# A change to a kernel

A Trainium2 kernel in Tile. Each change is traced through the code before it is run; then its result is given, and at the end why.

## The inputs

From the reference program:

~~~python
kernel_name = 'mk_adj_preln_d2_adj_256_8f8e17'
def setup_inputs(seed: int = 0):
    np.random.seed(seed)
    _w = jnp.asarray
    def _rec_inputs():
        import jax
        import jax.numpy as jnp
        _gk = jax.random.key(seed)
        x = -0.0005207 + 1.001 * jax.random.normal(jax.random.fold_in(_gk, 1), (8, 2048, 256), jnp.float32)
        _w = (1.0 + jnp.arange(2048, dtype=jnp.float32)) ** -0.5
        _w = _w / _w.mean()
        _pij = jnp.clip(0.0078125 * _w[:, None] * _w[None, :], 0.0, 1.0)
        _a = jax.random.uniform(jax.random.fold_in(_gk, 2), (2048, 2048)) < _pij
        adj = _a.astype(jnp.int32)
        return x, adj
    x, adj = _rec_inputs()
    def _L0_gnn_setup():
        import jax, jax.numpy as jnp
        import numpy as np
        import math
        CHUNK = 256
        NUM_HEADS = 4
        EPS = 1e-05
        key = jax.random.key(seed)
        ks = jax.random.split(key, 12)
        B, N, F = (4, 2048, 256)
        x = jax.random.normal(ks[0], (B, N, F), dtype=jnp.float32)
        adj_matrix = jax.random.randint(ks[1], (N, N), 0, 2, dtype=jnp.int32)
        s = 1.0 / math.sqrt(F)
        Wq = jax.random.normal(ks[2], (F, F), dtype=jnp.float32) * s
        bq = jnp.zeros((F,), dtype=jnp.float32)
        Wk = jax.random.normal(ks[3], (F, F), dtype=jnp.float32) * s
        bk = jnp.zeros((F,), dtype=jnp.float32)
        Wv = jax.random.normal(ks[4], (F, F), dtype=jnp.float32) * s
        bv = jnp.zeros((F,), dtype=jnp.float32)
        Wo = jax.random.normal(ks[5], (F, F), dtype=jnp.float32) * s
        bo = jnp.zeros((F,), dtype=jnp.float32)
        gamma = jnp.ones((F,), dtype=jnp.float32)
        beta = jnp.zeros((F,), dtype=jnp.float32)
        return {'x': x, 'adj_matrix': adj_matrix, 'Wq': Wq, 'bq': bq, 'Wk': Wk, 'bk': bk, 'Wv': Wv, 'bv': bv, 'Wo': Wo, 'bo': bo, 'gamma': gamma, 'beta': beta}
    _L0_gnn_all = _L0_gnn_setup()
    _L0_gnn_in = {k: v for k, v in _L0_gnn_all.items() if k in ('Wq', 'bq', 'Wk', 'bk', 'Wv', 'bv', 'Wo', 'bo', 'gamma', 'beta', )}
    del _L0_gnn_all
    def _L1_gnn_setup():
        import jax, jax.numpy as jnp
        import numpy as np
        IN_F = 256
        OUT_F = 256
        ALPHA = 0.01
        NEG_INF = -1000000000.0
        key = jax.random.key(seed)
        k_inp, k_adj, k_W, k_a = jax.random.split(key, 4)
        inp = jax.random.normal(k_inp, (8, 2048, IN_F), dtype=jnp.float32)
        adj = jax.random.randint(k_adj, (2048, 2048), 0, 2, dtype=jnp.int32)
        gain = 1.414
        lim_W = gain * np.sqrt(6.0 / (IN_F + OUT_F))
        W = jax.random.uniform(k_W, (IN_F, OUT_F), minval=-lim_W, maxval=lim_W, dtype=jnp.float32)
        lim_a = gain * np.sqrt(6.0 / (2 * OUT_F + 1))
        a = jax.random.uniform(k_a, (2 * OUT_F, 1), minval=-lim_a, maxval=lim_a, dtype=jnp.float32)
        return {'inp': inp, 'adj': adj, 'W': W, 'a': a}
    _L1_gnn_all = _L1_gnn_setup()
    _L1_gnn_in = {k: v for k, v in _L1_gnn_all.items() if k in ('W', 'a', )}
    del _L1_gnn_all
    return {
        "x": x,
        "adj": adj,
        "L0_gnn_Wq": _L0_gnn_in["Wq"],
        "L0_gnn_bq": _L0_gnn_in["bq"],
        "L0_gnn_Wk": _L0_gnn_in["Wk"],
        "L0_gnn_bk": _L0_gnn_in["bk"],
        "L0_gnn_Wv": _L0_gnn_in["Wv"],
        "L0_gnn_bv": _L0_gnn_in["bv"],
        "L0_gnn_Wo": _L0_gnn_in["Wo"],
        "L0_gnn_bo": _L0_gnn_in["bo"],
        "L0_gnn_gamma": _L0_gnn_in["gamma"],
        "L0_gnn_beta": _L0_gnn_in["beta"],
        "L1_gnn_W": _L1_gnn_in["W"],
        "L1_gnn_a": _L1_gnn_in["a"],
    }
~~~

## The kernel

This version passes the check below. Parts that the changes do not touch are left out, as marked.

~~~python
from contextlib import ExitStack
import concourse.bass as bass
import concourse.tile as tile
from concourse import mybir
from concourse.masks import make_identity
from concourse._compat import with_exitstack
F32 = mybir.dt.float32
BF16 = mybir.dt.bfloat16
I32 = mybir.dt.int32
I8 = mybir.dt.int8
AF = mybir.ActivationFunctionType
ALU = mybir.AluOpType
AX = mybir.AxisListType
PSUM = bass.MemoryType.PSUM
P = 128
# ... lines 16 to 22 left out
def gnn_two_layers(
# ... lines 24 to 35 left out
    gamma: bass.AP,
    beta: bass.AP,
# ... lines 38 to 40 left out
):
    nc = tc.nc
    B, N, F = x.shape
    FC = F // P
    DH = F // HEADS
    Q = P // 4
    NP = HEADS // 2
    NT = N // P
    NB = 512
    TB = NB // P
    NNB = N // NB
# ... lines 52 to 54 left out
    assert F == 256 and DH == 64 and N % NB == 0 and KT == 2
    const = ctx.enter_context(tc.tile_pool(name="const", bufs=1))
    xpool = ctx.enter_context(tc.tile_pool(name="xpool", bufs=2))
    small = ctx.enter_context(tc.tile_pool(name="small", bufs=4))
    ps = ctx.enter_context(tc.tile_pool(name="ps", bufs=2, space=PSUM))
    def ps_s():
        return ps.tile([P, 2, 512], F32, tag="s", name="ps_s")
    def ps_n():
        return ps.tile([P, 512], F32, tag="n", name="ps_n")
    def ps_t():
        return ps.tile([P, 512], F32, tag="t", name="ps_t")
    turn_about = [False, 0]
    def ps_m():
        if turn_about[0]:
            turn_about[1] += 1
# ... lines 70 to 81 stand in the diff
    make_identity(nc, ident)
    ident_b = const.tile([P, P], BF16, name="ident_b")
    nc.vector.tensor_copy(ident_b, ident)
    eps = const.tile([P, 1], F32, name="eps")
    nc.gpsimd.memset(eps, EPS)
    negshift = const.tile([P, 1], F32, name="negshift")
    nc.gpsimd.memset(negshift, -SHIFT)
    ones = const.tile([P, Q], F32, name="ones")
    nc.gpsimd.memset(ones, 1.0)
    wqT = const.tile([P, FC, F], F32, name="wqT")
    wkT = const.tile([P, FC, F], F32, name="wkT")
    wvT = const.tile([P, FC, F], F32, name="wvT")
    woT = const.tile([P, FC, F], F32, name="woT")
    w1s = const.tile([P, FC, F + 2], F32, name="w1s")
    kept = ctx.enter_context(tc.tile_pool(name="kept", bufs=1, space=bass.MemoryType.DRAM))
    bound_d = [kept.tile([P, NT, NB], I8, name=f"bound_d{nb}") for nb in range(NNB)]
    bounds, bounds1 = {}, {}
# ... lines 99 to 104 left out
    def store_bounds(nb):
        nc.sync.dma_start(bound_d[nb], bounds[nb])
    lone = const.tile([P, NT], F32, name="lone")
    missing = const.tile([P, NT, 2], F32, name="missing")
    g = const.tile([P, NT, F + 1], F32, name="g")
    nc.gpsimd.memset(g[:, :, F:F + 1], 1.0)
    def row(src):
        return bass.AP(tensor=src.tensor, offset=src.offset, ap=[[0, P], [1, F]])
    def row_bcast(src, name):
        t = const.tile([P, F], F32, name=name)
        nc.sync.dma_start(t, row(src))
        return t
    def column(src, name):
        t = const.tile([P, FC], F32, name=name)
        nc.sync.dma_start(t, src.rearrange("(c p) -> p c", p=P))
        return t
    def load_x(b, nb, tag, bufs):
        t = xpool.tile([P, TB, F], F32, tag=tag, name=tag, bufs=bufs)
        nc.sync.dma_start(t, x[b, nb * NB:(nb + 1) * NB, :].rearrange("(t p) f -> p t f", p=P))
        return t
    def hn_tile(name="hn"):
        return work.tile([P, 2, F], F32, tag="hn", name=name, bufs=5)
    def first(piece):
        piece.kind = "first"
        return piece
    def pe(piece):
        piece.kind = "pe"
        return piece
# ... lines 133 to 136 left out
    def load_output_weight(w):
        raw = hn_tile("raw")
        for c in range(FC):
# ... lines 140 to 145 left out
    def turn_weight(raw, wT):
        pt = ps_m()
        for di in range(FC):
            for do in range(FC):
                k = di * FC + do
                nc.tensor.transpose(pt[:, k * P:(k + 1) * P], raw[:, do, di * P:(di + 1) * P], ident)
        nc.vector.tensor_copy(wT.rearrange("p c f -> p (c f)"), pt)
    HALF = N // 2
    def load_rows(t, half):
        rows = xpool.tile([P, HALF], I32, tag="x", name="rows", bufs=NNB)
        nc.sync.dma_start(rows, adj[t * P:(t + 1) * P, half * HALF:(half + 1) * HALF])
        return rows
    def missing_of(rows, t, half):
        z = work.tile([P, HALF], BF16, tag="hn", name="z", bufs=5)
        nc.vector.tensor_scalar(
            z, rows, 0.0, 0.0, op0=ALU.is_equal, op1=ALU.add, accum_out=missing[:, t, half:half + 1]
        )
        return z
    def turn_missing(z):
        pt = ps.tile([P, 8, P], BF16, tag="t", name="ps_z")
        for k in range(8):
            nc.tensor.transpose(pt[:, k, :], z[:, k * P:(k + 1) * P], ident_b)
        return pt
    def keep_bounds(pt, t, half):
        nc.scalar.activation(
            bounds[t // TB][:, half * 8:(half + 1) * 8, (t % TB) * P:(t % TB + 1) * P], pt, AF.Copy,
            scale=-2.0 * CLIP * SC, bias=CLIP * SC,
        )
    def find_lone():
        nc.vector.tensor_reduce(lone, missing, AX.X, ALU.add)
        nc.vector.tensor_scalar(lone, lone, float(N), None, op0=ALU.is_equal)
    def adjacency(nb):
        got = {}
        parts = [(nb * TB + i, half) for i in range(TB) for half in range(2)]
        def load(i):
            got[i] = load_rows(*parts[i])
        def find(i):
            got[i] = missing_of(got[i], *parts[i])
        def turn(i):
            got[i] = turn_missing(got[i])
        def keep(i):
# ... lines 187 to 198 stand in the diff
        return todo
    def norm_stats(t4, mv, tiles):
        for t in tiles:
            stats = small.tile([P, 6], F32, tag="stats", name="stats")
            nc.vector.bn_stats(stats, t4[:, t, :])
            nc.vector.bn_aggr(mv[:, t, :], stats)
    def norm_power(mv, rn):
        nc.scalar.activation(rn[:, 0, :], mv[:, :, 1], AF.Ln, bias=eps)
        nc.scalar.activation(rn[:, 0, :], rn[:, 0, :], AF.Exp, scale=-0.5)
    def norm_shift(mv, rn):
        nc.vector.scalar_tensor_tensor(
            rn[:, 1, :], mv[:, :, 0], -1.0, rn[:, 0, :], op0=ALU.mult, op1=ALU.mult
        )
    def norm_tiles(tag, bufs):
        mv = small.tile([P, TB, 2], F32, tag="mv", name="mv")
        rn = small.tile([P, 2, TB], F32, tag=tag, name=tag, bufs=bufs)
        return mv, rn
    def normed(t4, rn, t2):
        hn = hn_tile()
        for i in range(2):
            t = 2 * t2 + i
            nc.scalar.activation(
                hn[:, i, :], t4[:, t, :], AF.Relu, bias=rn[:, 1, t:t + 1], scale=rn[:, 0, t:t + 1]
            )
        return hn
    def transposed(hns, c):
        pt = ps_m()
        for t in range(TB):
            nc.tensor.transpose(pt[:, t * P:(t + 1) * P], hns[t // 2][:, t % 2, c * P:(c + 1) * P], ident)
        return pt
    class Projection:
# ... lines 230 to 236 stand in the diff
            if tiles[0] == 0:
                self.mv[nb], self.rn[nb] = norm_tiles("krn", 2 * NNB)
            norm_stats(self.x[nb], self.mv[nb], tiles)
        def power(self, nb):
            norm_power(self.mv[nb], self.rn[nb])
        def shift(self, nb):
            norm_shift(self.mv[nb], self.rn[nb])
        def norm(self, nb, t2):
            self.hns.setdefault(nb, []).append(normed(self.x[nb], self.rn[nb], t2))
        def turn(self, nb, c):
            self.put(nb, c)
            self.take(nb, c)
# ... lines 249 to 260 stand in the diff
        def qk(self, nb, part=None, bank=ps_m):
            cols = slice(nb * NB, (nb + 1) * NB)
            for i, (w, b_c, dst) in enumerate(((wqT, bq_c, self.q), (wkT, bk_c, self.k))):
                for do in range(FC) if part in (None, i) else ():
                    pp = bank()
                    for di in range(FC):
                        nc.tensor.matmul(
                            pp, w[:, di, do * P:(do + 1) * P], self.hT[nb][:, di, :],
                            start=di == 0, stop=di == FC - 1,
                        )
                    nc.scalar.activation(dst[do][:, cols], pp, AF.Identity, bias=b_c[:, do:do + 1])
        def values(self, nb):
            if self.v is None:
                self.v = work.tile([P, NT, F], F32, tag="v", name="v", bufs=1)
            for t2 in range(TB // 2):
                pp = ps_m()
                for i in range(2):
                    t = 2 * t2 + i
                    for di in range(FC):
                        nc.tensor.matmul(
                            pp[:, i * F:(i + 1) * F], self.hT[nb][:, di, t * P:(t + 1) * P], wvT[:, di, :],
                            start=di == 0, stop=di == FC - 1,
                        )
                t0 = nb * TB + 2 * t2
                nc.vector.tensor_tensor(
                    self.v[:, t0:t0 + 2, :], pp.rearrange("p (i f) -> p i f", i=2),
                    bv_r[:, None, :].to_broadcast([P, 2, F]), op=ALU.add,
                )
    SYNC = mybir.DependencyInfo(mybir.DependencyClass.Sync, mybir.DependencyReason.DATA)
    def fence(before, after):
        nop = nc.sync.nop()
        for x in before:
            tc.add_manual_dep(nop.ins, x.ins.name, SYNC, reason="both write one bank of PSUM")
        for x in after:
            tc.add_manual_dep(x.ins, nop.ins.name, SYNC, reason="both write one bank of PSUM")
    class Attention:
        STEPS = [(nb, j) for nb in range(NNB) for j in range(NCH)]
        ORDER = [(0, 1), (0, 0), (1, 1), (1, 0)]
        def __init__(self, proj):
            self.q, self.k, self.v = proj.q, proj.k, proj.v
            self.before, self.rest = {}, ()
            self.s, self.e, self.both, self.num, self.total, self.rz, self.prod, self.ctxT = ({} for _ in range(8))
        def logits(self, n, o, kt):
            nb, j = self.STEPS[n]
            p, i = self.ORDER[o]
            rows = slice(i * DH, (i + 1) * DH)
            if kt == 0:
                self.s[n, o] = ps_s()
# ... lines 309 to 314 left out
        def values(self, n, half, c, kt):
            nb, j = self.STEPS[n]
            rows = slice(half * DH, (half + 1) * DH)
            started = (n, c) in self.num
            if not started:
                self.num[n, c] = ps_n()
            made = []
            for h in range(HEADS):
                p, i = divmod(h, 2)
                at = h * DH + c * Q
                made.append(nc.tensor.matmul(
                    self.num[n, c][h * Q:(h + 1) * Q, :], self.v[rows, j * KT + kt, at:at + Q],
                    self.e[n, p][rows, i * KT + kt, :],
                    start=not started, stop=half == (1 if c else 0) and kt == KT - 1,
                ))
            return made
        def sums(self, n, half):
# ... lines 332 to 354 left out
        def add(self, n, p):
            self.both[n, p] = work.tile([P, 2, NB], F32, tag="both", name="both")
            e = self.e[n, p].rearrange("p (i k) q -> p k i q", k=KT)
            nc.gpsimd.tensor_tensor(self.both[n, p], e[:, 0], e[:, 1], op=ALU.add)
# ... lines 359 to 377 left out
        def begin(self, f, pieces=()):
            self.run(pieces, "first")
            if self.has(f - 3):
                made = {}
                for kt in range(KT):
                    for half, c in ((0, 0), (1, 1)):
                        made.setdefault(c, []).extend(self.values(f - 3, half, c, kt))
                for c in range(2):
                    fence(self.before.pop((f - 3, c)), made[c])
            if self.has(f - 1):
                self.clip(f - 1, 0)
            if self.has(f - 3):
                self.invert(f - 3)
            if self.has(f - 2):
                self.exponentials(f - 2, 3)
            if self.has(f - 1):
                self.exponentials(f - 1, 0)
            self.run(pieces, "pe")
            if self.has(f - 1):
                for kt in range(KT):
                    self.logits(f - 1, 1, kt)
                    self.logits(f - 1, 2, kt)
            if self.has(f - 3):
                self.scale(f - 3, 0)
                self.scale(f - 3, 1)
            if self.has(f - 2):
                self.add(f - 2, 1)
            if self.has(f - 3):
                self.gather(f - 3)
            self.rest = pieces
        def end(self, f, pieces=()):
# ... lines 409 to 416 left out
            if self.has(f - 2):
                made = {}
                for kt in range(KT):
                    for half, c in ((0, 1), (1, 0)):
                        made.setdefault(c, []).extend(self.values(f - 2, half, c, kt))
# ... lines 422 to 425 left out
            if self.has(f - 2):
                sums = self.sums(f - 2, 1)
# ... lines 428 to 431 left out
            self.run(pieces, None)
            self.run(pieces, "pe")
            if self.has(f - 2):
                fence(sums, self.sums(f - 2, 0))
            if self.has(f):
                self.logits(f, 0, 1)
            if self.has(f - 1):
                self.clip(f - 1, 3)
                self.add(f - 1, 0)
        @staticmethod
        def run(pieces, kind):
            for piece in pieces:
                if getattr(piece, "kind", None) == kind:
                    piece()
    class Between:
        def __init__(self, nb, proj, attention, sd, sums):
            self.nb, self.proj, self.attention, self.sd, self.sums = nb, proj, attention, sd, sums
            self.hn0, self.pp, self.hns = {}, {}, []
        def load(self):
            self.x4 = load_x(self.proj.b, self.nb, "x", NNB)
        def residual(self, t2):
            self.hn0[t2] = normed(self.x4, self.proj.rn[self.nb], t2)
        def output(self, t2):
            ctxT = self.attention.ctxT[self.nb]
            pp = self.pp[t2] = ps_m()
            for i in range(2):
                t = 2 * t2 + i
                for c in range(FC):
                    nc.tensor.matmul(
                        pp[:, i * F:(i + 1) * F], ctxT[:, c, t * P:(t + 1) * P], woT[:, c, :],
                        start=c == 0, stop=c == FC - 1,
                    )
        def take(self, t2):
            if t2 == 0:
                self.o4 = work.tile([P, TB, F], F32, tag="o4", name="o4", bufs=1)
                self.mv, self.rn = norm_tiles("rn", 4)
            nc.vector.tensor_tensor(
                self.o4[:, 2 * t2:2 * t2 + 2, :], self.pp[t2].rearrange("p (i f) -> p i f", i=2),
                self.hn0[t2], op=ALU.add,
            )
        def bias(self, t2):
            hn = self.hn0[t2]
            nc.vector.tensor_tensor(hn, hn, bo_r[:, None, :].to_broadcast([P, 2, F]), op=ALU.add)
        def stats(self, tiles):
            norm_stats(self.o4, self.mv, tiles)
        def power(self):
            norm_power(self.mv, self.rn)
        def shift(self):
            norm_shift(self.mv, self.rn)
        def scaled(self, tiles):
            for t in tiles:
                o = self.o4[:, t, :]
# ... lines 484 to 499 stand in the diff
            norm_stats(self.x4, self.mv1, tiles)
        def power1(self):
            norm_power(self.mv1, self.rn1)
        def shift1(self):
            norm_shift(self.mv1, self.rn1)
# ... lines 505 to 516 stand in the diff
            for di in range(FC):
                nc.tensor.matmul(
                    pp[:, 0:F + 2], self.hT[:, di, t * P:(t + 1) * P], w1s[:, di, :],
                    start=di == 0, stop=di == FC - 1,
                )
        def keep(self, t):
            pp = self.pp[t]
# ... lines 524 to 564 stand in the diff
            self.b, self.blocks, self.sd, self.sums = b, blocks, sd, sums
            self.src = {}
            self.cd = small.tile([P, 2, NT], F32, tag="cd", name="cd", bufs=2)
        def mean(self):
            hsum = self.hsum
            pm = ps_m()[:, 0:F]
            for c in range(FC):
                nc.tensor.matmul(
                    pm, hsum[:, c:c + 1].to_broadcast([P, P]), w1s[:, c, 0:F], start=c == 0, stop=c == FC - 1
                )
            self.average = work.tile([P, F], F32, tag="mean", name="mean", bufs=1)
            nc.scalar.activation(self.average, pm, AF.Relu, scale=1.0 / N)
        def total(self):
            hsum = self.hsum = small.tile([P, FC], F32, tag="hsum", name="hsum", bufs=1)
            nc.vector.tensor_reduce(hsum, self.sums.rearrange("p n c -> p c n"), AX.X, ALU.add)
        def targets(self, t0=0, t1=NT):
            d = self.sd[:, 1, t0:t1]
            nc.scalar.activation(self.cd[:, 0, t0:t1], d, AF.Exp)
            nc.scalar.activation(self.cd[:, 1, t0:t1], d, AF.Exp, scale=SLOPE, bias=negshift)
        def sources(self, nb):
            pt = ps_m() if nb < 2 or nb % 2 else ps_s()[:, 0, :]
            for i in range(TB):
                t = TB * nb + i
                nc.tensor.transpose(
                    pt[:, i * P:(i + 1) * P], self.sd[:, 0, t:t + 1].to_broadcast([P, P]), ident
                )
            self.src[nb] = work.tile([P, NB], F32, tag="hn", name="src", bufs=5)
            nc.scalar.activation(self.src[nb], pt, AF.Exp, scale=1.0 - SLOPE, bias=negshift)
        def weights(self, nb, j4):
            w = work.tile([P, 4, NB], F32, tag="e", name="w", bufs=5)
            for i in range(4):
                j = 4 * j4 + i
                nc.vector.tensor_scalar(
                    w[:, i, :], self.src[nb], self.cd[:, 0, j:j + 1], self.cd[:, 1, j:j + 1],
                    op0=ALU.mult, op1=ALU.max,
                )
                if i % 2:
                    two = w[:, i - 1:i + 1, :]
                    nc.vector.scalar_tensor_tensor(
                        two, bounds1[nb][:, j - 1:j + 1, :], 0.0, two, op0=ALU.is_gt, op1=ALU.mult
                    )
            return w
        def accumulators(self, nb):
            if nb % 2 == 0:
                return [a[:, i, :] for a in (ps_s(), ps_s()) for i in range(2)]
            return [ps_n(), ps_t(), ps_n(), ps_t()]
        def products(self, accs, w, j4):
            pairs = [(i, t) for i in range(4) for t in range(TB)]
            if 4 * j4 + 4 == NT:
                pairs = [(i, t) for t in range(TB) for i in range(4)]
            for i, t in pairs:
                j = 4 * j4 + i
                nc.tensor.matmul(
                    accs[t][:, 0:F + 1], w[:, i, t * P:(t + 1) * P], g[:, j, :],
                    start=j == 0, stop=j == NT - 1,
                )
        def finish(self, nb, accs, store=False):
            x4 = self.blocks[nb].x4
            for t in range(TB):
                acc = accs[t]
                rz = small.tile([P, 1], F32, tag="rz1", name="rz1")
                nc.vector.tensor_scalar(rz, acc[:, F:F + 1], 1e-37, None, op0=ALU.max)
                nc.vector.reciprocal(rz, rz)
                r = work.tile([P, F], F32, tag="r", name="r")
                nc.scalar.activation(r, acc[:, 0:F], AF.Relu, scale=rz)
                nc.vector.scalar_tensor_tensor(
                    r, self.average, lone[:, nb * TB + t:nb * TB + t + 1], r, op0=ALU.mult, op1=ALU.add
                )
                nc.gpsimd.tensor_tensor(x4[:, t, :], x4[:, t, :], r, op=ALU.add)
                if store:
                    at = (nb * TB + t) * P
                    nc.sync.dma_start(out[self.b, at:at + P, :], x4[:, t, :])
        def store(self, nb):
            nc.sync.dma_start(
                out[self.b, nb * NB:(nb + 1) * NB, :].rearrange("(t p) f -> p t f", p=P), self.blocks[nb].x4
            )
    E = mybir.EngineType
    ctx.enter_context(tc.manual_schedule(engines={E.PE, E.DVE, E.Activation, E.Pool, E.SP}))
    STEPS = len(Attention.STEPS)
    STEPS2 = 2 * STEPS
    HALVES = STEPS2 + 6
    PER = STEPS2 // NNB
# ... lines 647 to 656 left out
    nearest = [(t, half) for t in range(TB) for half in range(2)]
    rows = {i: load_rows(*nearest[i]) for i in range(4)}
    proj.stats(0, range(TB))
    proj.power(0)
    for name, wT in (("q", wqT), ("k", wkT), ("v", wvT)):
        turn_weight(raws[name], wT)
    proj.shift(0)
# ... lines 664 to 669 left out
    gamma_r = row_bcast(gamma, "gamma_r")
    beta_r = row_bcast(beta, "beta_r")
    found = {i: missing_of(rows.pop(i), *nearest[i]) for i in range(2)}
    bounds[0] = bound_tile()
    proj.stats(1, range(TB))
    proj.power(1)
    proj.shift(1)
    for nb in range(NNB):
        for i in (2 * nb, 2 * nb + 1):
            keep_bounds(turn_missing(found.pop(i)), *nearest[i])
            if i + 4 < len(nearest):
                rows[i + 4] = load_rows(*nearest[i + 4])
        if nb + 1 < NNB:
            proj.norm(nb + 1, 0)
        proj.qk(nb, bank=ps_h)
        if nb + 1 < NNB:
            proj.norm(nb + 1, 1)
            for i in (2 * nb + 2, 2 * nb + 3):
                found[i] = missing_of(rows.pop(i), *nearest[i])
            if nb + 2 < NNB:
                proj.load(nb + 2)
            proj.turn(nb + 1, 0)
            proj.turn(nb + 1, 1)
            if nb + 2 < NNB:
                proj.stats(nb + 2, range(TB))
                proj.power(nb + 2)
                proj.shift(nb + 2)
        proj.values(nb)
    def layer1_weight():
        nc.sync.dma_start(w1s[:, :, 0:F], w1.rearrange("(c p) f -> p c f", p=P))
    def layer1_vector(i):
        a_r = work.tile([P, F], F32, tag="r", name="a_r")
        nc.sync.dma_start(a_r, row(a1[i * F:(i + 1) * F, 0]))
        prod = hn_tile("prod")
        for c in range(FC):
            nc.vector.scalar_tensor_tensor(
                prod[:, c, :], w1s[:, c, 0:F], 1.0, a_r, op0=ALU.mult, op1=ALU.mult,
                accum_out=w1s[:, c, F + i:F + i + 1],
            )
    once = {
        1: [lambda: raws.update(o=load_output_weight(wo)), layer1_weight],
        2: [lambda: store_bounds(0)],
        5: [pe(lambda: turn_weight(raws["o"], woT))],
        6: [lambda: layer1_vector(0)],
        7: [lambda: layer1_vector(1)],
        HALVES - PER: [find_lone],
    }
    for nb in range(1, NNB):
        for n, pieces in sorted(adjacency(nb).items()):
# ... lines 719 to 736 stand in the diff
        ws, accs = {}, {}
# ... lines 738 to 748 stand in the diff
        if b == 0:
# ... lines 750 to 791 stand in the diff
                for piece in todo.pop(n):
                    piece()
        for f in range(2, STEPS + 3):
# ... lines 795 to 817 stand in the diff
        last.take(1)
# ... lines 819 to 843 stand in the diff
        if ahead:
            ahead.norm(3, 0)
            ahead.norm(3, 1)
            ahead.qk(2)
        last.norm1(0)
# ... lines 849 to 866 stand in the diff
            one.targets()
# ... lines 868 to 887 stand in the diff
                one.sources(nb + 1)
            one.products(accs[nb], ws.pop(i), j4)
            if j4 == 0 and nb > 0:
                one.finish(nb - 1, accs[nb - 1])
            if j4 == 0 and nb > 0 and nb + 1 < NNB:
                fetch(bounds1, nb + 1)
            if ahead and (nb, j4) == (NNB - 1, 0):
# ... lines 895 to 917 stand in the diff
]
def kernel(**inputs):
    import numpy as _np
    import concourse.bacc as _bacc
    import concourse.tile as _tile
    from concourse import mybir as _mybir
    from concourse.bass_utils import run_bass_kernel_spmd as _run
    nc = _bacc.Bacc("TRN2", target_bir_lowering=False, num_devices=1)
    arrays, args = {}, []
    for name in _INS:
        a = _np.ascontiguousarray(inputs[name])
        arrays[f"in_{name}_dram"] = a
        args.append(nc.dram_tensor(f"in_{name}_dram", a.shape, _mybir.dt.from_np(a.dtype), kind="ExternalInput").ap())
    shape = tuple(arrays["in_x_dram"].shape)
    args.append(nc.dram_tensor("out_0_dram", shape, F32, kind="ExternalOutput").ap())
# ... lines 933 to 936 left out
~~~

## The check

Each version is built for the chip and then run in the instruction-level simulator with its race detector on. The run must end, and the outputs must be finite and agree with the reference within bounds. A version can fail by a data race, a semaphore race, a deadlock, NaN or inf, wrong values, a read of memory that it has not written, or a refusal by the build. The simulator fills memory that was never written with NaN and refuses most reads of bytes that still belong to an earlier tile. Tile gives a tile its slot at its first write; tiles of one tag take their slots in the order in which the code first writes them, while other ready work may be reordered; a deadlock over slots is found when the kernel is built.

## Change 1, to the kernel above

~~~diff
--- before.py
+++ after.py
@@ -70,12 +70,8 @@
             if turn_about[1] % 2:
                 return ps_n()
         return ps_t()
-    halves = []
     def ps_h():
-        if not halves:
-            t = ps_s()
-            halves.extend([t[:, 0, :], t[:, 1, :]])
-        return halves.pop(0)
+        return ps_s()[:, 0, :]
     nc.scalar.preload_act_table_set("natural_log_exp_and_others")
     work = ctx.enter_context(tc.tile_pool(name="work", bufs=2, reuse_waits="tile"))
     ident = const.tile([P, P], F32, name="ident")
@@ -187,12 +183,13 @@
             if i == 0:
                 bounds[nb] = bound_tile()
             keep_bounds(got.pop(i), *parts[i])
-        loads = [-2, -1, 3, 4, 6, 8, 10, 12]
-        turns = [3, 4, 6, 8, 10, 12, 14, 15]
+        loads = [-3, -2, 1, 2, 5, 6, 9, 10]
+        finds = [0, 1, 2, 3, 8, 9, 10, 11]
+        turns = [2, 2, 4, 4, 10, 10, 12, 12]
         todo = {}
-        for i, (l, t) in enumerate(zip(loads, turns)):
+        for i, (l, f, t) in enumerate(zip(loads, finds, turns)):
             todo.setdefault(l, []).append(lambda i=i: load(i))
-            todo.setdefault(t - 1, []).append(lambda i=i: find(i))
+            todo.setdefault(f, []).append(lambda i=i: find(i))
             todo.setdefault(t, []).append(pe(lambda i=i: turn(i)))
             todo.setdefault(t + 1, []).append(first(lambda i=i: keep(i)))
         todo.setdefault(17, []).append(lambda: store_bounds(nb))
@@ -230,7 +227,7 @@
         def __init__(self, b):
             self.b = b
             self.q = self.k = self.v = None
-            self.x, self.mv, self.rn, self.hns, self.hT = {}, {}, {}, {}, {}
+            self.x, self.mv, self.rn, self.hns, self.hT, self.pt = ({} for _ in range(6))
         def load(self, nb):
             self.x[nb] = load_x(self.b, nb, "xp", 2)
         def stats(self, nb, tiles):
@@ -249,12 +246,12 @@
         def put(self, nb, c):
             if c == 0:
                 self.hT[nb] = work.tile([P, FC, NB], F32, tag="hT", name="hT")
-            self.pt = transposed(self.hns[nb], c)
+            self.pt[c] = transposed(self.hns[nb], c)
         def take(self, nb, c):
             if c == 0:
-                nc.vector.tensor_copy(self.hT[nb][:, 0, :], self.pt)
+                nc.vector.tensor_copy(self.hT[nb][:, 0, :], self.pt.pop(c))
             else:
-                nc.scalar.activation(self.hT[nb][:, 1, :], self.pt, AF.Copy)
+                nc.scalar.activation(self.hT[nb][:, 1, :], self.pt.pop(c), AF.Copy)
         def tiles(self):
             self.q = [work.tile([P, N], F32, tag=f"q{i}", name=f"q{i}", bufs=1) for i in range(NP)]
             self.k = [work.tile([P, N], F32, tag=f"k{i}", name=f"k{i}", bufs=1) for i in range(NP)]
@@ -484,16 +481,15 @@
                 nc.scalar.activation(
                     o, o, AF.Identity, bias=self.rn[:, 1, t:t + 1], scale=self.rn[:, 0, t:t + 1]
                 )
-        def gamma(self):
-            nc.vector.tensor_tensor(
-                self.o4, self.o4, gamma_r[:, None, :].to_broadcast([P, TB, F]), op=ALU.mult
-            )
-        def beta(self):
-            nc.vector.tensor_tensor(
-                self.x4, self.x4, beta_r[:, None, :].to_broadcast([P, TB, F]), op=ALU.add
-            )
-        def add(self):
-            nc.vector.tensor_tensor(self.x4, self.x4, self.o4, op=ALU.add)
+        def gamma(self, t2):
+            o = self.o4[:, 2 * t2:2 * t2 + 2, :]
+            nc.vector.tensor_tensor(o, o, gamma_r[:, None, :].to_broadcast([P, 2, F]), op=ALU.mult)
+        def beta(self, t2):
+            x2 = self.x4[:, 2 * t2:2 * t2 + 2, :]
+            nc.vector.tensor_tensor(x2, x2, beta_r[:, None, :].to_broadcast([P, 2, F]), op=ALU.add)
+        def add(self, t2):
+            two = slice(2 * t2, 2 * t2 + 2)
+            nc.vector.tensor_tensor(self.x4[:, two, :], self.x4[:, two, :], self.o4[:, two, :], op=ALU.add)
         def stats1(self, tiles):
             if tiles[0] == 0:
                 self.mv1, self.rn1 = norm_tiles("rn", 4)
@@ -505,12 +501,13 @@
         def norm1(self, t2):
             self.hns.append(normed(self.x4, self.rn1, t2))
         def turn1(self, c):
-            self.pt = transposed(self.hns, c)
+            self.pt = getattr(self, "pt", {})
+            self.pt[c] = transposed(self.hns, c)
         def keep1(self, c):
             if c == 0:
                 self.hT = work.tile([P, FC, NB], F32, tag="hT", name="hT")
             nc.scalar.activation(
-                self.hT[:, c, :], self.pt, AF.Copy, accum_out=self.sums[:, self.nb, c:c + 1]
+                self.hT[:, c, :], self.pt.pop(c), AF.Copy, accum_out=self.sums[:, self.nb, c:c + 1]
             )
         def values(self, t):
             pp = self.pp[t] = ps_m()
@@ -524,41 +521,55 @@
             at = self.nb * TB + t
             nc.scalar.activation(g[:, at, 0:F], pp[:, 0:F], AF.Copy)
             nc.vector.tensor_copy(self.sd[:, :, at], pp[:, F:F + 2])
+        def ends(self, part):
+            if part == 0:
+                self.turn1(0)
+                self.keep1(0)
+                self.turn1(1)
+                self.keep1(1)
+            else:
+                for t in range(TB):
+                    self.values(t)
+                    self.keep(t)
         def beside(self):
+            late = self.nb == NNB - 2
             todo = {
-                -1: [self.load],
-                1: [lambda: self.residual(0)],
-                2: [lambda: self.residual(1)],
-                3: [lambda: self.bias(0)],
-                4: [lambda: self.bias(1)],
-                5: [self.beta],
-                6: [pe(lambda: self.output(0))],
-                7: [first(lambda: self.take(0)), pe(lambda: self.output(1))],
-                8: [first(lambda: self.take(1))],
-                9: [lambda: self.stats(range(0, 2))],
-                10: [lambda: self.stats(range(2, 4))],
-                11: [self.power],
-                12: [self.shift],
-                13: [lambda: self.scaled(range(0, 2))],
-                14: [lambda: self.scaled(range(2, 4))],
-                15: [self.gamma],
-                16: [self.add],
-                17: [lambda: self.stats1(range(0, 2))],
-                18: [lambda: self.stats1(range(2, 4))],
-                19: [self.power1],
-                20: [self.shift1],
+                -3: [self.load],
+                -1: [lambda: self.residual(0)],
+                0: [lambda: self.residual(1)],
+                1: [lambda: self.bias(0)],
+                2: [lambda: self.bias(1)],
+                6: [pe(lambda: self.output(0)), pe(lambda: self.output(1))],
+                7: [first(lambda: self.take(0)), first(lambda: self.take(1))],
+                8: [lambda: self.beta(0)],
+                13: [self.power],
+                14: [self.shift, lambda: self.beta(1)],
+                15: [lambda: self.scaled(range(0, 2))],
+                16: [lambda: self.scaled(range(2, 4))],
             }
-            if self.nb < NNB - 2:
-                todo.update({
-                    21: [lambda: self.norm1(0)],
-                    22: [lambda: self.norm1(1)],
-                    24: [pe(lambda: self.turn1(0))],
-                    25: [first(lambda: self.keep1(0)), pe(lambda: self.turn1(1))],
-                    26: [first(lambda: self.keep1(1))],
-                })
+            for t in range(TB):
+                todo[9 + t] = [lambda t=t: self.stats([t])]
+            def at(n, *pieces):
+                todo.setdefault(n, []).extend(pieces)
+            for t2 in range(2):
+                at(18 + t2, lambda t2=t2: self.gamma(t2))
+                at(20 + t2, lambda t2=t2: self.add(t2))
+            if late:
+                return todo
+            m = 28 if self.nb == 0 else 26
+            for t in range(TB):
+                at(m + t, lambda t=t: self.stats1([t]))
+            at(m + 4, self.power1)
+            at(m + 5, self.shift1)
+            at(m + 6, lambda: self.norm1(0))
+            at(m + 7, lambda: self.norm1(1))
+            if self.nb == 0:
+                for c in range(FC):
+                    at(36, pe(lambda c=c: self.turn1(c)))
+                    at(37, first(lambda c=c: self.keep1(c)))
                 for t in range(TB):
-                    todo.setdefault(26 + t, []).append(pe(lambda t=t: self.values(t)))
-                    todo.setdefault(27 + t, []).append(first(lambda t=t: self.keep(t)))
+                    at(40 + t // 2 * 2, pe(lambda t=t: self.values(t)))
+                    at(41 + t // 2 * 2, first(lambda t=t: self.keep(t)))
             return todo
     class Layer1:
         def __init__(self, b, blocks, sd, sums):
@@ -719,18 +730,18 @@
             once.setdefault(max((nb - 1) * PER + n, 0), []).extend(pieces)
     for piece in once.pop(0):
         piece()
-    stored = []
     projs = {0: proj, 1: Projection(1)}
     att = Attention(proj)
     att.begin(0)
     att.end(0)
     att.begin(1)
     att.end(1)
+    unfinished = None
     for b in range(B):
         sd = small.tile([P, 2, NT], F32, tag="sd", name="sd", bufs=2)
         sums = small.tile([P, NNB, FC], F32, tag="sums", name="sums", bufs=2)
         blocks = [Between(nb, projs[b], att, sd, sums) for nb in range(NNB)]
-        mid, last = blocks[NNB - 2:]
+        low, mid, last = blocks[NNB - 3:]
         ahead = projs.get(b + 1)
         one = Layer1(b, blocks, sd, sums)
         pieces1 = [(nb, j4) for nb in range(NNB) for j4 in range(NT // 4)]
@@ -738,11 +749,12 @@
         todo = {}
         def at(n, *pieces):
             todo.setdefault(n, []).extend(pieces)
+        def weights(i):
+            ws[i] = one.weights(*pieces1[i])
         def early(i):
             one.products(accs[0], ws.pop(i), i)
         def fetch(of, nb):
             of[nb] = fetch_bounds(nb)
-        at(5, *stored)
         for nb in range(NNB - 1):
             for n, pieces in blocks[nb].beside().items():
                 at((nb + 1) * PER + n, *pieces)
@@ -750,42 +762,41 @@
             for n, pieces in once.items():
                 at(n, *pieces)
             for nb in range(NNB):
-                n = 12 * nb + 8
-                at(n - 5, lambda nb=nb: ahead.load(nb))
-                at(n, lambda nb=nb: ahead.stats(nb, range(0, 2)))
-                at(n + 1, lambda nb=nb: ahead.stats(nb, range(2, 4)))
-                at(n + 2, lambda nb=nb: ahead.power(nb))
-                at(n + 3, lambda nb=nb: ahead.shift(nb))
+                n = 12 * nb + 5
+                at(n - 2, lambda nb=nb: ahead.load(nb))
+                for t in range(TB):
+                    at(n + t, lambda nb=nb, t=t: ahead.stats(nb, [t]))
+                at(n + 4, lambda nb=nb: ahead.power(nb))
+                at(n + 5, lambda nb=nb: ahead.shift(nb))
         else:
-            at(5, lambda: fetch(bounds, 1))
-            at(PER + 3, lambda: fetch(bounds, 2))
-            at(2 * PER + 3, lambda: fetch(bounds, 3))
-        at(3 * PER + 3, lambda: fetch(bounds1, 0))
+            at(6, lambda: fetch(bounds, 1))
+            at(PER + 4, lambda: fetch(bounds, 2))
+            at(2 * PER + 4, lambda: fetch(bounds, 3))
+        at(3 * PER + 4, lambda: fetch(bounds1, 0))
         at(STEPS2 + 2, lambda: fetch(bounds1, 1))
-        at(STEPS2 - 8, last.load)
-        at(STEPS2 - 5, lambda: last.residual(0))
-        at(STEPS2 - 4, lambda: last.residual(1))
-        at(STEPS2 - 3, lambda: last.bias(0))
-        at(STEPS2 - 2, lambda: last.bias(1))
-        at(STEPS2 + 3, last.beta)
+        at(STEPS2 - 6, last.load)
+        at(STEPS2 - 1, lambda: last.residual(0))
+        at(STEPS2, lambda: last.residual(1))
+        at(STEPS2 + 1, lambda: last.bias(0))
+        at(STEPS2 + 2, lambda: last.bias(1))
+        at(STEPS2 + 3, lambda: last.beta(0))
+        at(STEPS2 + 4, lambda: last.beta(1))
+        at(STEPS2 + 2, pe(lambda: low.turn1(0)), pe(lambda: low.turn1(1)))
+        at(STEPS2 + 3, first(lambda: low.keep1(0)), first(lambda: low.keep1(1)))
         if ahead:
             at(STEPS2 - 14, lambda: ahead.load(0))
             at(STEPS2 - 13, lambda: ahead.load(1))
             at(STEPS2 - 11, lambda: ahead.norm(0, 0))
             at(STEPS2 - 10, lambda: ahead.norm(0, 1))
-            at(STEPS2 - 2, pe(lambda: ahead.put(0, 0)))
-            at(STEPS2 - 1, first(lambda: ahead.take(0, 0)), pe(lambda: ahead.put(0, 1)))
-            at(STEPS2, first(lambda: ahead.take(0, 1)))
+            for c in range(FC):
+                at(STEPS2 - 2, pe(lambda c=c: ahead.put(0, c)))
+                at(STEPS2 - 1, first(lambda c=c: ahead.take(0, c)))
             at(STEPS2 + 2, pe(lambda: ahead.tiles()), pe(lambda: ahead.qk(0, 0, ps_h)), lambda: ahead.norm(1, 0))
             at(STEPS2 + 3, pe(lambda: ahead.qk(0, 1, ps_h)), lambda: ahead.norm(1, 1))
         else:
-            at(STEPS2 + 1, lambda: one.targets(0, 2 * TB))
-            at(STEPS2 + 2, pe(lambda: one.sources(0)))
-            def begin1():
-                accs[0] = one.accumulators(0)
-                ws[0] = one.weights(0, 0)
-                early(0)
-            at(STEPS2 + 3, pe(begin1))
+            at(STEPS2 - 1, lambda: one.targets(0, TB))
+            at(STEPS2, pe(lambda: one.sources(0)))
+            at(STEPS2 + 3, lambda: weights(0))
         turn_about[0] = False
         for n in sorted(todo):
             if n < 4:
@@ -795,23 +806,26 @@
             if f == STEPS + 2:
                 turn_about[0] = True
             att.begin(f, todo.pop(2 * f, []))
+            if unfinished:
+                unfinished()
+                unfinished = None
             att.end(f, todo.pop(2 * f + 1, []))
         assert not todo
+        low.ends(1)
         if ahead:
             ahead.load(2)
             ahead.turn(1, 0)
             ahead.turn(1, 1)
+        mid.stats1(range(TB))
+        mid.power1()
+        mid.shift1()
+        if ahead:
+            ahead.values(0)
+        else:
+            accs[0] = one.accumulators(0)
+            early(0)
         mid.norm1(0)
         mid.norm1(1)
-        if ahead:
-            ahead.values(0)
-        else:
-            ws[1] = one.weights(0, 1)
-            early(1)
-        mid.turn1(0)
-        mid.keep1(0)
-        mid.turn1(1)
-        mid.keep1(1)
         last.output(0)
         last.output(1)
         last.take(0)
@@ -819,25 +833,31 @@
         if ahead:
             ahead.norm(2, 0)
             ahead.norm(2, 1)
-            ahead.load(3)
-        for t in range(TB):
-            mid.values(t)
-            mid.keep(t)
+        else:
+            one.targets(TB, 2 * TB)
+            weights(1)
+        mid.ends(0)
         if ahead:
             ahead.qk(1)
         else:
-            one.targets(2 * TB, 3 * TB)
-            ws[2] = one.weights(0, 2)
+            early(1)
         last.stats(range(TB))
         last.power()
         last.shift()
         last.scaled(range(TB))
-        if ahead:
+        mid.ends(1)
+        if ahead:
+            ahead.load(3)
             ahead.turn(2, 0)
             ahead.turn(2, 1)
             ahead.values(1)
-        last.gamma()
-        last.add()
+        else:
+            one.targets(2 * TB, 3 * TB)
+            weights(2)
+            early(2)
+        for t2 in range(2):
+            last.gamma(t2)
+            last.add(t2)
         last.stats1(range(TB))
         last.power1()
         last.shift1()
@@ -849,18 +869,11 @@
         last.norm1(1)
         if ahead:
             ahead.values(2)
-        else:
-            early(2)
-        last.turn1(0)
-        last.keep1(0)
-        last.turn1(1)
-        last.keep1(1)
+        last.ends(0)
         if ahead:
             ahead.turn(3, 0)
             ahead.turn(3, 1)
-        for t in range(TB):
-            last.values(t)
-            last.keep(t)
+        last.ends(1)
         one.total()
         if ahead:
             ahead.qk(3, 0)
@@ -868,20 +881,22 @@
             one.sources(0)
             one.sources(1)
             ahead.qk(3, 1)
-            ws[0] = one.weights(0, 0)
+            weights(0)
             one.mean()
+            weights(1)
             ahead.values(3)
         else:
             one.targets(3 * TB, NT)
             one.sources(1)
-            ws[3] = one.weights(0, 3)
+            weights(3)
             one.mean()
+            weights(4)
         far = projs[b + 2] = Projection(b + 2) if b + 2 < B else None
         for i, (nb, j4) in enumerate(pieces1):
             if not ahead and i < 3:
                 continue
-            if i + 1 < len(pieces1):
-                ws[i + 1] = one.weights(*pieces1[i + 1])
+            if i + 2 < len(pieces1):
+                weights(i + 2)
             if nb not in accs:
                 accs[nb] = one.accumulators(nb)
             if j4 == 1 and nb + 1 < NNB and nb + 1 not in one.src:
@@ -895,23 +910,27 @@
                 fetch(bounds, 0)
             if j4 == 1 and nb > 0:
                 one.store(nb - 1)
-            if far and j4 == 1:
-                far.load(nb)
-            if far and j4 == 2:
-                far.stats(nb, range(TB))
-                far.power(nb)
-            if far and j4 == 3:
-                far.shift(nb)
-            if ahead and i == len(pieces1) - 3:
+            if far and i in (0, 2, 5, 8):
+                far.load((0, 2, 5, 8).index(i))
+            if far and i in (1, 3, 6, 9):
+                n = (1, 3, 6, 9).index(i)
+                far.stats(n, range(TB))
+                far.power(n)
+                far.shift(n)
+            if ahead and i == len(pieces1) - 4:
                 att = Attention(ahead)
                 att.begin(0)
                 att.end(0)
+            if ahead and i == len(pieces1) - 3:
+                att.begin(1)
             if ahead and i == len(pieces1) - 2:
-                att.begin(1)
-        if ahead:
-            att.end(1)
-        one.finish(NNB - 1, accs[NNB - 1], store=not ahead)
-        stored = [lambda one=one: one.store(NNB - 1)]
+                att.end(1)
+        if ahead:
+            def unfinished(one=one, acc=accs[NNB - 1]):
+                one.finish(NNB - 1, acc)
+                one.store(NNB - 1)
+        else:
+            one.finish(NNB - 1, accs[NNB - 1], store=True)
 _INS = [
     "x", "adj", "L0_gnn_Wq", "L0_gnn_bq", "L0_gnn_Wk", "L0_gnn_bk", "L0_gnn_Wv", "L0_gnn_bv",
     "L0_gnn_Wo", "L0_gnn_bo", "L0_gnn_gamma", "L0_gnn_beta", "L1_gnn_W", "L1_gnn_a",
~~~

### Trace

1. The diff in order.
 - `ps_h`: each call takes a whole `ps_s()` slot (tag "s", 2 slots) and uses half 0.
 - `adjacency`: new load, find and turn halves; tags "x" (4 slots), "hn" (5) and "t" (2).
 - `Projection`: `pt` becomes a dict keyed by c.
 - `Between`: `gamma`, `beta` and `add` work on tile pairs; `pt` is a dict; `ends` is new; `beside` is retimed.
 - Outer loop: `unfinished`, `low`, `weights(i)`, retimed stats, fetches and `last` pieces, and `low.turn1` at 66.
 - Tail: new order, weights two pieces ahead, `far` loads by i, attention start one piece earlier, last finish deferred into the next batch.

2. Constants. N=2048, P=128, NT=16, KT=2. The line giving NCH is left out; NT/KT gives 8, so STEPS=32, STEPS2=64, PER=16, HALVES=70. The loop `range(2, STEPS + 3)` runs halves 4 to 69. The latest piece is `mid.add(1)` at 48+21=69, so `assert not todo` holds.

3. Does whole-slot `ps_h` deadlock? In the prologue each `qk` tile is read by its activation right after its matmuls. At 66, `begin(33)` calls `exponentials(31, 3)` before the pe pieces, and no logits of step 32 exist. Both "s" slots have their last readers written earlier. Closed.

4. Tag "t", two slots. Paired turns now hold both. Adjacency turns sit at 2, 4, 10 and 12 modulo 16, output at 6, block 0 `turn1` at 52, values at 56 and 58, `put` at 62, `low.turn1` at 66. All are even halves, so those from half 4 on run in `begin` after any `invert(f - 3)`. Their takers are `first` pieces of the next odd half. The body of `sums` and the start of `end` are left out. If the totals live in tag "t", they are written in `end` after its `first` pieces and read by `invert` before the next pe pieces. No pair is placed at an odd half; `turn_weight` at 5 uses one tile and copies it at once. Nothing printed forms a cycle.

5. Tag "x", four slots, batch 0. Frame nb=3 starts at 32: loads 29, 30, 33, 34, 37, 38, 41, 42; finds 32 to 35 and 40 to 43. Block 0 and 1 x4 load at 13 and 29. At 30 there are two x4 and two rows, four in all. At 33 the list holds `find(1)` before `load(2)`, because the i loop appends in that order; likewise at 41 and 42. Block 2 loads at 45, after the last find at 43, and `last.load` at 58 takes the fourth slot. Closed with no slot to spare.

6. Tag "hn", five slots, batch with `ahead`:
 - block 2 residual 47, 48, read by take at 55
 - block 0 norm1 50, 51, turned at 52
 - ahead norm 53, 54, put at 62
 - last residual 63, 64
 - low norm1 64, 65, turned at 66
 - ahead norm(1) 66, 67

 The peak is four. In adjacency frame 16, residual 15, 16 and z at 16, 17 make four; turns at 18 free two before z at 18, 19. In the last batch `one.sources(0)` at 64 adds src: two of last, src and two of low make five. `low.turn1` at 66 frees two; `mid.norm1` brings it back to five, and `last.take` then frees two. Closed exactly at the limit.

7. Tag "o4" has one slot. Block 0 is added at 36, 37 and block 1 taken at 39; block 1 is added at 52, 53 and block 2 taken at 55; mid is added at 68, 69 and `last.take` comes after the loop. Values: `residual` reads x4 at 15, 16, `beta` alters it at 24 and 30, `scaled` ends at 32, `gamma` is 34, 35 and `add` 36, 37. The pairs cover tiles 0 to 3 once each. Closed.

8. Tag "hT", two slots by the pool default. Block 0 hT runs from 53 to values at 58. Ahead's hT[0] starts at 63 and low's at 67. `low.ends(1)` reads low's before `ahead.turn(1, 0)` writes another. `ahead.values(0)` is the last read of hT[0] before `mid.ends(0)`. `mid.ends(1)` precedes `ahead.turn(2, 0)`, and `ahead.values(1)` and `(2)` precede `last.ends(0)`. Never a third.

9. Are statistics ready? `low.stats1` is 58 to 61, power 62, shift 63, norms 64 and 65. Block 0 has 44 to 51. Mid's `stats1` comes after the loop, past its adds. In batch 0 `ahead.load` at 12nb+3 precedes its stats at 12nb+5; the last end at 44, before reloads at 50. `low`'s `keep1` fills `sums` before `one.total()`.

10. Last batch. `one.targets(0, TB)` at 63 needs sd of block 0, kept at 57 and 59. `weights(0)` at 67 has src[0] from 64 and `bounds1[0]` fetched at 52. `early(0)` needs g tiles 0 to 3. `targets(TB, 2 * TB)` follows `low.ends(1)`; `targets(2 * TB, 3 * TB)` and `early(2)` follow `mid.ends(1)`; `weights(3)` follows `last.ends(1)`. `weights(4)` reads src[1], just made, and `bounds1[1]` from 66. Every read has its writer first.

11. Lookahead of two. At i=6 `weights(8)` reads src[2], made at i=5, and `bounds1[2]`, fetched at i=4. At i=10 `weights(12)` reads src[3] from i=9 and `bounds1[3]` from i=8. Tag "e", five slots: the e allocation lines are left out. At i=13, w14 and w15 remain after the products and e of step 0 begins; at i=14, w15 plus two e tiles. Five is not exceeded.

12. Early attention at i=12: `one.finish(2, ...)` stands above it in the body, so accs[2] (both "s" slots) is read before `att.end(0)` writes logits. `fetch(bounds, 0)` also comes first. The bound tag's slot count is left out; with two, bounds1[2] was last read by `weights(11)` at i=9.

13. Can the deferred finish deadlock? accs[3] holds both "n" and both "t" slots. Between it and `unfinished()` come only `end(1)` and `begin(2)`. For b>=1 the first todo key is 6 (`fetch(bounds, 1)`), because the ahead-stats pieces belong to the b == 0 branch. `begin(2)` has no step f-3, so it runs no values or invert. The first `ps_n` use is `values(0, ...)` in `end(2)`, after the finish. The defaults `one=one, acc=accs[NNB - 1]` bind the old objects. `average` has one slot, and its next writer is the next batch's `mean`. The x4 store is written at half 4 and the next load of tag "x" is at 13. The store waits for Pool after earlier PE products, so the fence nops behind it on SP close no loop.

14. Tag "xp", two slots: `far.load(2)` at i=5 follows `far.stats(0)` at i=1, and `far.load(3)` at i=8 follows stats of 1 at i=3. `ahead.load(3)` in the tail takes the slot of x[1], normed at 67. Tag "krn", eight slots: far's four replace this batch's, last read by residuals at 64.

15. Operands: the PSUM readers are still DVE and ACT, Pool gets only SBUF, and the new slices are whole tile pairs. The Trainium skill's PSUM page bars GpSimd from PSUM, and no new line gives it such an operand.

16. Weighing: no fault was found. The riskiest access is the read of accs[3] after `begin(2)`, closed by the empty todo below 6 and by `values` first appearing in `end(2)`. What remains is the tight "hn" and "x" counts and the unseen lines of `end` and `sums`. The forecast is that the version passes.

Verdict before the run: it passes the check (chance of passing: 84 in 100).

### Result

The version passed the check. It also gave the right result on a Trainium2 chip.

## Why change 1 passed

A near version deadlocked:

~~~text
DeadlockException: Deadlock detected!
Tile both_2848 (needed by I-2849, InstTensorTensor from kernel.py::355) is waiting for a slot of tag 'both' (without tag= or offset=, a tile's tag is its name) of pool 'work' (bufs=2); all of that tag's slots are held by both_2726, both_2784.
Tile o4_2789 (needed by I-2792, InstTensorTensor from kernel.py::465) is waiting for a slot of tag 'o4' (without tag= or offset=, a tile's tag is its name) of pool 'work' (bufs=1); all of that tag's slots are held by o4_1785.
Tile ps_t_2822 (needed by I-2823, InstMatmult from kernel.py::333) is waiting for a slot of tag 't' of pool 'ps' (bufs=2); all of that tag's slots are held by ps_t_2753, ps_t_2758.
[cut]
~~~

From that version to this one (the hunks that bear on the fault; 2 others are left out):

~~~diff
--- before.py
+++ after.py
@@ -554,18 +552,16 @@
             def at(n, *pieces):
                 todo.setdefault(n, []).extend(pieces)
-            at(m, lambda: self.gamma(0))
-            at(m + 1, lambda: self.gamma(1))
+            for t2 in range(2):
+                at(18 + t2, lambda t2=t2: self.gamma(t2))
+                at(20 + t2, lambda t2=t2: self.add(t2))
             if late:
-                at(19, lambda: self.add(0))
-                at(20, lambda: self.add(1))
                 return todo
-            at(24, lambda: self.add(0))
-            at(25, lambda: self.add(1))
+            m = 28 if self.nb == 0 else 26
             for t in range(TB):
-                at(26 + t, lambda t=t: self.stats1([t]))
-            at(30, self.power1)
-            at(31, self.shift1)
-            at(32, lambda: self.norm1(0))
-            at(33, lambda: self.norm1(1))
+                at(m + t, lambda t=t: self.stats1([t]))
+            at(m + 4, self.power1)
+            at(m + 5, self.shift1)
+            at(m + 6, lambda: self.norm1(0))
+            at(m + 7, lambda: self.norm1(1))
             if self.nb == 0:
                 for c in range(FC):
@@ -816,9 +812,9 @@
             att.end(f, todo.pop(2 * f + 1, []))
         assert not todo
+        low.ends(1)
         if ahead:
             ahead.load(2)
             ahead.turn(1, 0)
             ahead.turn(1, 1)
-        low.ends(1)
         mid.stats1(range(TB))
         mid.power1()
~~~

`o4` is allocated with `bufs=1`, so a block's `add` must be written before the next block's `take(0)`. `beside` pieces are placed at `(nb + 1) * PER + n`. Here `add` sits at n = 20 and 21, so block 0 adds at 36 and 37, and block 1 takes at 7 + 32 = 39. Block 1 adds at 52 and 53 before block 2 takes at 55.

The near version had `at(24, ...)` and `at(25, ...)`: block 0 would add at 40 and 41, after the take at 39. Both run on DVE in written order, so the take waits for a slot that only a later DVE instruction releases. That is `o4_2789` held by `o4_1785`. The held `ps_t_2753` and `ps_t_2758` are likely the two `output` tiles awaiting `take`; `ps_t_2822` and `both_2848` are stuck behind them.

The message is cut and names no `hT`. By the code, the near order also put `ahead.turn(1, 0)` before `low.ends(1)`: a third `hT` in two slots, with `ahead.values(0)` still to come. Likely a second deadlock, not run alone. The deciding rules are slots at first write (the check's statement), `bufs` in the code and the written order that `tc.manual_schedule` fixes on DVE.

The trace in hindsight. The forecast was right. Step 7 decided it: it set the adds at 36, 37 and 52, 53 against the takes at 39 and 55, exactly the order the near version broke. Step 8 closed the `hT` order in the tail. One statement in step 13 is false: `end(1)` and `begin(2)` are not all that comes between accs[3] and `unfinished()`. accs[3] is made at i=12, and `begin(0)` and `end(0)` follow in that iteration, `begin(1)` at i=13 and `end(1)` at i=14, before its last products at i=15. The conclusion stands, because none of these calls reaches `values`: `has(f - 3)` and `has(f - 2)` ask for steps below 0. Step 2 took NCH as 8 by division; steps 4, 11 and 12 leaned on left-out lines for `sums`, tag "e" and the bound tiles. The message confirms step 4's guess that a matmul needs tag 't' there. The pass settles the tight "hn" and "x" counts, and that the left-out allocations cause no slot deadlock.

To carry over. When pieces of a manually ordered software pipeline are retimed, check for each single-slot tag that the last use by one block is written before the first write by the next, with real step numbers including the block offset; do the same for two-slot tags in the tail.
